# Serialising the Pool engine's constant fills in a raw-semaphore recommender kernel and renumbering the waits on them

A Trainium2 kernel in raw Bass, reviewed for correctness before it was run.

## The reference

~~~python
import numpy as np
import jax
import jax.numpy as jnp
def _softmax(x, axis=-1):
    return jax.nn.softmax(x, axis=axis)
def _gelu(x):
    return jax.nn.gelu(x, approximate=True)
def _silu(x):
    return jax.nn.silu(x)
def _sigmoid(x):
    return jax.nn.sigmoid(x)
def _layernorm(x, axis=-1, eps=1e-05):
    m = jnp.mean(x, axis=axis, keepdims=True)
    v = jnp.var(x, axis=axis, keepdims=True)
    return (x - m) / jnp.sqrt(v + eps)
def _scatter_add(tgt, idx, src, axis=0):
    return tgt.at[idx].add(src)
def _segment_sum(src, seg, n):
    return jax.ops.segment_sum(src, seg, n)
kernel_name = 'mk_rec_standalone_d1_rec_r8_082f31'
def setup_inputs(seed: int=0):
    np.random.seed(seed)
    _w = jnp.asarray
    def _rec_inputs():
        import jax
        import jax.numpy as jnp
        _rk = jax.random.key(seed)
        r_x = jax.random.randint(jax.random.fold_in(_rk, 1), (512, 10246), 0, 2, jnp.int32)
        return r_x
    r_x = _rec_inputs()
    def _L0_rec_setup():
        import jax, jax.numpy as jnp
        import numpy as np
        B = 2048
        D = 32
        def _mean_bag(multi_hot_f, W):
            out = multi_hot_f @ W.T
            return out / jnp.sum(multi_hot_f, axis=1, keepdims=True)
        key = jax.random.key(seed)
        ks = jax.random.split(key, 16)
        s = 0.02
        inp = {'x': jax.random.randint(ks[0], (B, 10246), 0, 2, dtype=jnp.int64) if jax.config.jax_enable_x64 else jax.random.randint(ks[0], (B, 10246), 0, 2, dtype=jnp.int32), 'emb_rate': jax.random.normal(ks[1], (6, D), jnp.float32) * s, 'W_genre': jax.random.normal(ks[2], (D, 25), jnp.float32) * s, 'W_director': jax.random.normal(ks[3], (D, 2186), jnp.float32) * s, 'W_actor': jax.random.normal(ks[4], (D, 8030), jnp.float32) * s, 'emb_gender': jax.random.normal(ks[5], (2, D), jnp.float32) * s, 'emb_age': jax.random.normal(ks[6], (7, D), jnp.float32) * s, 'emb_occ': jax.random.normal(ks[7], (21, D), jnp.float32) * s, 'emb_area': jax.random.normal(ks[8], (3402, D), jnp.float32) * s, 'W1': jax.random.normal(ks[9], (64, 8 * D), jnp.float32) * s, 'b1': jnp.zeros((64,), jnp.float32), 'W2': jax.random.normal(ks[10], (64, 64), jnp.float32) * s, 'b2': jnp.zeros((64,), jnp.float32), 'Wout': jax.random.normal(ks[11], (1, 64), jnp.float32) * s, 'bout': jnp.zeros((1,), jnp.float32)}
        return inp
    _L0_rec_all = _L0_rec_setup()
    _L0_rec_in = {k: v for k, v in _L0_rec_all.items() if k in ('emb_rate', 'W_genre', 'W_director', 'W_actor', 'emb_gender', 'emb_age', 'emb_occ', 'emb_area', 'W1', 'b1', 'W2', 'b2', 'Wout', 'bout')}
    del _L0_rec_all
    return {'r_x': r_x, 'L0_rec_emb_rate': _L0_rec_in['emb_rate'], 'L0_rec_W_genre': _L0_rec_in['W_genre'], 'L0_rec_W_director': _L0_rec_in['W_director'], 'L0_rec_W_actor': _L0_rec_in['W_actor'], 'L0_rec_emb_gender': _L0_rec_in['emb_gender'], 'L0_rec_emb_age': _L0_rec_in['emb_age'], 'L0_rec_emb_occ': _L0_rec_in['emb_occ'], 'L0_rec_emb_area': _L0_rec_in['emb_area'], 'L0_rec_W1': _L0_rec_in['W1'], 'L0_rec_b1': _L0_rec_in['b1'], 'L0_rec_W2': _L0_rec_in['W2'], 'L0_rec_b2': _L0_rec_in['b2'], 'L0_rec_Wout': _L0_rec_in['Wout'], 'L0_rec_bout': _L0_rec_in['bout']}
def reference(r_x, L0_rec_emb_rate, L0_rec_W_genre, L0_rec_W_director, L0_rec_W_actor, L0_rec_emb_gender, L0_rec_emb_age, L0_rec_emb_occ, L0_rec_emb_area, L0_rec_W1, L0_rec_b1, L0_rec_W2, L0_rec_b2, L0_rec_Wout, L0_rec_bout):
    import jax
    import jax.numpy as jnp
    def _L0_rec_ref(x, emb_rate, W_genre, W_director, W_actor, emb_gender, emb_age, emb_occ, emb_area, W1, b1, W2, b2, Wout, bout):
        import jax, jax.numpy as jnp
        import numpy as np
        B = 2048
        D = 32
        def _mean_bag(multi_hot_f, W):
            out = multi_hot_f @ W.T
            return out / jnp.sum(multi_hot_f, axis=1, keepdims=True)
        rate_idx = x[:, 0]
        genre = x[:, 1:26].astype(jnp.float32)
        director = x[:, 26:2212].astype(jnp.float32)
        actor = x[:, 2212:10242].astype(jnp.float32)
        gender_idx = x[:, 10242]
        age_idx = x[:, 10243]
        occ_idx = x[:, 10244]
        area_idx = x[:, 10245]
        item_emb = jnp.concatenate([emb_rate[rate_idx], _mean_bag(genre, W_genre), _mean_bag(director, W_director), _mean_bag(actor, W_actor)], axis=1)
        user_emb = jnp.concatenate([emb_gender[gender_idx], emb_age[age_idx], emb_occ[occ_idx], emb_area[area_idx]], axis=1)
        h = jnp.concatenate([item_emb, user_emb], axis=1)
        h = jax.nn.relu(h @ W1.T + b1)
        h = jax.nn.relu(h @ W2.T + b2)
        return h @ Wout.T + bout
    y = _L0_rec_ref(r_x, L0_rec_emb_rate, L0_rec_W_genre, L0_rec_W_director, L0_rec_W_actor, L0_rec_emb_gender, L0_rec_emb_age, L0_rec_emb_occ, L0_rec_emb_area, L0_rec_W1, L0_rec_b1, L0_rec_W2, L0_rec_b2, L0_rec_Wout, L0_rec_bout)
    return y
_drawn_inputs = setup_inputs
def setup_inputs(seed=0):
    import zlib
    import numpy as np
    out = dict(_drawn_inputs(seed))
    spreads = {'L0_rec_b1': (0.0, 0.1), 'L0_rec_b2': (0.0, 0.1)}
    factors = {'L0_rec_emb_rate': 5.955,
     'L0_rec_W_genre': 8.0,
     'L0_rec_W_director': 176.995,
     'L0_rec_W_actor': 200.0,
     'L0_rec_emb_gender': 3.702,
     'L0_rec_emb_age': 4.55,
     'L0_rec_emb_occ': 7.127,
     'L0_rec_emb_area': 6.097}
    for name, (base, spread) in spreads.items():
        noise = np.random.default_rng([zlib.crc32(name.encode()), seed]).standard_normal(out[name].shape)
        drawn = base * np.exp(spread * noise) if base else spread * noise
        out[name] = jnp.asarray(drawn.astype(out[name].dtype))
    for name, factor in factors.items():
        out[name] = (out[name] * factor).astype(out[name].dtype)
    return out
~~~

## The kernel before

This version failed with a data race:

~~~text
RaceCondition: Serialization hazard (Pool instruction with Q7 core 2 writing SBUF partitions 32-47 then Pool instruction with Q7 core 0 writing SBUF partitions 32-47): the earlier instruction is Pool instruction #9 and engine Pool is only synchronized with Pool instructions through #5 when the current instruction issues; two Q7 cores both reading, or both writing, the same 16 SBUF partitions at the same time can corrupt data and hang the Pool engine (seen on trn2 hardware). Make the Pool engine wait for the earlier instruction's completion before it issues the current one.
Earlier instruction:
I-142 :  PL Memset out=[dt.float32@actor_sum_set:[[512, 128], [1, 512]]] mode=Const constant=0 
Current instruction:
I-143 :  PL Memset out=[dt.float32@area_t_set+16384:[[512, 1], [1, 512]]] mode=Const constant=1065353216 
~~~

~~~python
import concourse.bass as bass
from concourse import mybir
from contextlib import ExitStack
P = 128
BATCH = 512
BLOCKS = BATCH // P
D = 32
HID = 64
BAG = D + 1
Z = HID + 1
GENRE, DIRECTOR, ACTOR = 25, 2186, 8030
AREA_ROWS = 3402
TABLES = (6, 2, 7, 21)
TROWS = sum(TABLES)
DIR_CHUNKS = DIRECTOR // P
DIR_REST = DIRECTOR - DIR_CHUNKS * P
ACT_CHUNKS = -(-ACTOR // P)
CHUNKS = 1 + DIR_CHUNKS + ACT_CHUNKS
GENRE_AT, TABLE_AT = 32, 64
GROUP = 4
SLOTS = 4
LOOPS = 4
LOOPED = LOOPS * SLOTS
TAIL = [4, 4, 4, 2, 1, 1]
assert 1 + GROUP * LOOPED + sum(TAIL) == CHUNKS
COLS = {}
_at = 0
for _name, _n in (("idx", 4), ("tables", P), ("w1_tables", HID), ("w1_area", HID), ("r_genre", Z),
                  ("r_director", Z), ("r_actor", Z), ("w2", HID), ("wout", HID), ("bout", 1)):
    COLS[_name] = (_at, _at + _n)
    _at += _n
PCOLS = _at
def build(nc, x_rows, area_index, weights, params, emb_area, out):
    fp32 = mybir.dt.float32
    int32 = mybir.dt.int32
    ALU = mybir.AluOpType
    ACT = mybir.ActivationFunctionType
    AX = mybir.AxisListType
    with ExitStack() as ctx:
        def sb(name, shape, dt=fp32):
            return ctx.enter_context(nc.sbuf_tensor(name, shape, dt))
        def pb(name, shape):
            return ctx.enter_context(nc.psum_tensor(name, shape, fp32))
        def sem(name):
            return ctx.enter_context(nc.semaphore(name))
        x = sb("x", [P, CHUNKS * BATCH], fp32)
        x_int = x[:, :].bitcast(int32)
        w = sb("w", [P, CHUNKS * BAG])
        par = sb("par", [P, PCOLS])
        ident = sb("ident", [P, P])
        area_raw = sb("area_raw", [P, BLOCKS], int32)
        area_clamped = sb("area_clamped", [P, BLOCKS])
        area_wrap = sb("area_wrap", [P, BLOCKS])
        area_row = sb("area_row", [P, BLOCKS], int32)
        area_emb = sb("area_emb", [P, BLOCKS * D])
        area_t = sb("area_t", [BAG, BATCH])
        clamped = sb("clamped", [P, BATCH])
        is_row = sb("is_row", [P, BATCH])
        onehot = sb("onehot", [P, BATCH])
        table_t = sb("table_t", [P, BATCH])
        genre_sum = sb("genre_sum", [BAG, BATCH])
        director_sum = sb("director_sum", [P, BATCH])
        actor_sum = sb("actor_sum", [P, BATCH])
        recip = sb("recip", [P, 3, BLOCKS])
        h1 = sb("h1", [P, BLOCKS, HID])
        h1_t = sb("h1_t", [Z, BATCH])
        scored = sb("scored", [P, BLOCKS, Z])
        y = sb("y", [P, BLOCKS])
        ps_actor = pb("ps_actor", [P, BATCH])
        ps_director = pb("ps_director", [P, BATCH])
        ps_genre = pb("ps_genre", [P, BATCH])
        ps_table = pb("ps_table", [P, BATCH])
        ps_area = pb("ps_area", [P, BATCH])
        ps_user = pb("ps_user", [P, BLOCKS, P])
        ps_z = pb("ps_z", [P, BLOCKS, P])
        ps_h = pb("ps_h", [P, BLOCKS, P])
        def col(name, rows=slice(0, P)):
            a, b = COLS[name]
            return par[rows, a:b]
        area_index_in = sem("area_index_in")
        params_in = sem("params_in")
        weights_in = [sem(f"weights_in{i}") for i in range(3)]
        x_in = [sem(f"x_in{s}") for s in range(SLOTS)]
        tail_in = [sem(f"tail_in{s}") for s in range(len(TAIL))]
        mixed_in = sem("mixed_in")
        x_float = sem("x_float")
        zeroed = sem("zeroed")
        ident_zero = sem("ident_zero")
        ident_ready = sem("ident_ready")
        area_step = sem("area_step")
        area_gathered = sem("area_gathered")
        hot_step = sem("hot_step")
        onehot_ready = sem("onehot_ready")
        table_picked = sem("table_picked")
        table_copied = sem("table_copied")
        area_turned = sem("area_turned")
        area_copied = sem("area_copied")
        user_done = sem("user_done")
        genre_done = sem("genre_done")
        genre_copied = sem("genre_copied")
        director_done = sem("director_done")
        director_copied = sem("director_copied")
        z_done = sem("z_done")
        z_used = sem("z_used")
        recip_done = sem("recip_done")
        h1_ready = sem("h1_ready")
        actor_done = sem("actor_done")
        actor_copied = sem("actor_copied")
        h1_turned = sem("h1_turned")
        h1_copied = sem("h1_copied")
        h2_done = sem("h2_done")
        score_step = sem("score_step")
        out_done = sem("out_done")
        tail_first = [1 + GROUP * LOOPED + sum(TAIL[:i]) for i in range(len(TAIL))]
        W_PARTS = [0, 1 + DIR_CHUNKS, 1 + DIR_CHUNKS + ACT_CHUNKS // 2, CHUNKS]
        block = ctx.enter_context(nc.Block())
        @block.sync
        def _(sync):
            sync.dma_start(x_int[:, 0:BATCH], x_rows[:, 0:BATCH]).then_inc(mixed_in, 16)
            for s in range(SLOTS):
                at = (1 + GROUP * s) * BATCH
                sync.dma_start(x_int[:, at:at + GROUP * BATCH],
                               x_rows[:, at:at + GROUP * BATCH]).then_inc(x_in[s], 16)
            with sync.Fori(1, LOOPS) as k:
                for s in range(SLOTS):
                    sync.wait_ge(x_in[s], k * 16)
                    at = k * (SLOTS * GROUP * BATCH) + (1 + GROUP * s) * BATCH
                    sync.dma_start(x_int[:, bass.ds(at, GROUP * BATCH)],
                                   x_rows[:, bass.ds(at, GROUP * BATCH)]).then_inc(x_in[s], 16)
            for i, n in enumerate(TAIL):
                if i < SLOTS:
                    sync.wait_ge(x_in[i], LOOPS * 16)
                at = tail_first[i] * BATCH
                sync.dma_start(x_int[:, at:at + n * BATCH],
                               x_rows[:, at:at + n * BATCH]).then_inc(tail_in[i], 16)
            sync.wait_ge(score_step, 2)
            sync.dma_start(out, y[:, :]).then_inc(out_done, 16)
            sync.wait_ge(out_done, 16)
        @block.scalar
        def _(act):
            act.dma_start(area_raw[:, :], area_index).then_inc(area_index_in, 16)
            act.dma_start(par[:, :], params).then_inc(params_in, 16)
            for i in range(3):
                a, b = W_PARTS[i] * BAG, W_PARTS[i + 1] * BAG
                act.dma_start(w[:, a:b], weights[:, a:b]).then_inc(weights_in[i], 16)
            act.wait_ge(table_picked, 1)
            nc.scalar.copy(table_t[:, :], ps_table[:, :]).then_inc(table_copied, 1)
            act.wait_ge(genre_done, 1)
            nc.scalar.copy(genre_sum[:, :], ps_genre[0:BAG, :]).then_inc(genre_copied, 1)
            act.wait_ge(area_turned, 1)
            nc.scalar.copy(area_t[0:D, :], ps_area[0:D, :]).then_inc(area_copied, 1)
            act.wait_ge(director_done, 1)
            act.wait_ge(zeroed, 1)
            nc.scalar.copy(director_sum[0:BAG, :], ps_director[0:BAG, :]).then_inc(director_copied, 1)
            nc.scalar.copy(director_sum[64:64 + BAG, :], ps_director[64:64 + BAG, :])\
                .then_inc(director_copied, 1)
            act.wait_ge(actor_done, 1)
            nc.scalar.copy(actor_sum[64:64 + BAG, :], ps_actor[64:64 + BAG, :]).then_inc(actor_copied, 1)
            act.wait_ge(h1_turned, 1)
            nc.scalar.activation(h1_t[0:HID, 0:2 * P], ps_h[0:HID, 0:2, :], ACT.Relu).then_inc(h1_copied, 1)
        @block.gpsimd
        def _(pool):
            pool.memset(ident[:, :], 0.0).then_inc(ident_zero, 1)
            pool.wait_ge(ident_zero, 1)
            pool.affine_select(out=ident[:, :], in_=ident[:, :], compare_op=ALU.not_equal, fill=1.0,
                               base=0, pattern=[[-1, P]], channel_multiplier=1).then_inc(ident_ready, 1)
            pool.memset(director_sum[:, :], 0.0)
            pool.memset(actor_sum[:, :], 0.0)
            pool.memset(area_t[D:D + 1, :], 1.0)
            pool.memset(h1_t[HID:HID + 1, :], 1.0).then_inc(zeroed, 1)
            pool.wait_ge(area_step, 3)
            for c in range(BLOCKS):
                pool.indirect_dma_start(area_emb[:, c * D:(c + 1) * D], None, emb_area,
                                        bass.IndirectOffsetOnAxis(ap=area_row[:, c:c + 1], axis=0))\
                    .then_inc(area_gathered, 16)
        @block.vector
        def _(dve):
            dve.wait_ge(area_index_in, 16)
            nc.vector.tensor_scalar(area_clamped[:, :], area_raw[:, :], float(-AREA_ROWS),
                                    float(AREA_ROWS - 1), ALU.max, ALU.min).then_inc(area_step, 1)
            dve.wait_ge(area_step, 1)
            nc.vector.tensor_scalar(area_wrap[:, :], area_clamped[:, :], 0.0, float(AREA_ROWS),
                                    ALU.is_lt, ALU.mult).then_inc(area_step, 1)
            dve.wait_ge(area_step, 2)
            nc.vector.tensor_tensor(area_row[:, :], area_clamped[:, :], area_wrap[:, :],
                                    ALU.add).then_inc(area_step, 1)
            dve.wait_ge(mixed_in, 16)
            nc.vector.tensor_copy(x[:, 0:BATCH], x_int[:, 0:BATCH]).then_inc(x_float, 1)
            dve.wait_ge(params_in, 16)
            dve.wait_ge(x_float, 1)
            rows = slice(TABLE_AT, TABLE_AT + TROWS)
            nc.vector.tensor_scalar(clamped[rows, :], x[rows, 0:BATCH], par[rows, 0:1], par[rows, 1:2],
                                    ALU.max, ALU.min).then_inc(hot_step, 1)
            dve.wait_ge(hot_step, 1)
            nc.vector.tensor_scalar(is_row[rows, :], clamped[rows, :], par[rows, 2:3], None,
                                    ALU.is_equal).then_inc(hot_step, 1)
            dve.wait_ge(hot_step, 2)
            nc.vector.scalar_tensor_tensor(onehot[rows, :], clamped[rows, :], par[rows, 3:4], is_row[rows, :],
                                           ALU.is_equal, ALU.add).then_inc(onehot_ready, 1)
            with dve.Fori(0, LOOPS) as k:
                for s in range(SLOTS):
                    dve.wait_ge(x_in[s], k * 16 + 16)
                    at = k * (SLOTS * GROUP * BATCH) + (1 + GROUP * s) * BATCH
                    nc.vector.tensor_copy(x[:, bass.ds(at, GROUP * BATCH)],
                                          x_int[:, bass.ds(at, GROUP * BATCH)]).then_inc(x_float, 1)
            dve.wait_ge(user_done, 1)
            nc.vector.tensor_copy(h1[:, :, :], ps_user[:, :, 0:HID]).then_inc(h1_ready, 1)
            def add_mean(bag):
                dve.wait_ge(z_done, bag + 1)
                nc.vector.reciprocal(recip[:, bag, :], ps_z[:, :, HID]).then_inc(recip_done, 1)
                dve.wait_ge(recip_done, bag + 1)
                dve.wait_ge(h1_ready, 1 + BLOCKS * bag)
                for c in range(BLOCKS):
                    nc.vector.scalar_tensor_tensor(h1[:, c, :], ps_z[:, c, 0:HID], recip[:, bag, c:c + 1],
                                                   h1[:, c, :], ALU.mult, ALU.add).then_inc(h1_ready, 1)
            add_mean(0)
            add_mean(1)
            for i, n in enumerate(TAIL):
                dve.wait_ge(tail_in[i], 16)
                at = tail_first[i] * BATCH
                nc.vector.tensor_copy(x[:, at:at + n * BATCH], x_int[:, at:at + n * BATCH]).then_inc(x_float, 1)
            nc.vector.tensor_copy(scored[:, :, HID], col("bout").to_broadcast([P, BLOCKS]))
            dve.wait_ge(actor_done, 1)
            dve.wait_ge(zeroed, 1)
            nc.vector.tensor_copy(actor_sum[0:BAG, :], ps_actor[0:BAG, :]).then_inc(actor_copied, 1)
            add_mean(2)
            dve.wait_ge(h1_turned, 2)
            nc.vector.tensor_scalar(h1_t[0:HID, 2 * P:4 * P], ps_h[0:HID, 2:4, :], 0.0, None,
                                    ALU.max).then_inc(h1_copied, 1)
            dve.wait_ge(h2_done, 1)
            nc.vector.scalar_tensor_tensor(
                scored[:, :, 0:HID], ps_user[:, :, 0:HID], 0.0,
                col("wout").rearrange("p (a n) -> p a n", a=1).to_broadcast([P, BLOCKS, HID]),
                ALU.max, ALU.mult).then_inc(score_step, 1)
            dve.wait_ge(score_step, 1)
            nc.vector.tensor_reduce(y[:, :], scored[:, :, :], AX.X, ALU.add).then_inc(score_step, 1)
        @block.tensor
        def _(pe):
            def x_chunk(c, rows=slice(0, P)):
                return x[rows, c * BATCH:(c + 1) * BATCH]
            def w_chunk(c, rows=slice(0, P)):
                return w[rows, c * BAG:(c + 1) * BAG]
            def bag_chunk(c):
                half = 64 * (c % 2)
                director = c <= DIR_CHUNKS
                ps = ps_director if director else ps_actor
                first = c == 1 if director else c <= DIR_CHUNKS + 2
                last = c > DIR_CHUNKS - 2 if director else c > CHUNKS - 3
                return nc.tensor.matmul(ps[half:half + BAG, :], w_chunk(c), x_chunk(c), start=first, stop=last)
            pe.wait_ge(weights_in[0], 16)
            pe.wait_ge(x_float, 1)
            rows = slice(GENRE_AT, GENRE_AT + 32)
            nc.tensor.matmul(ps_genre[0:BAG, :], w_chunk(0, rows), x_chunk(0, rows),
                             start=True, stop=True).then_inc(genre_done, 1)
            rows = slice(0, 32)
            nc.tensor.matmul(ps_director[0:BAG, :], w_chunk(0, rows), x_chunk(0, rows), start=True, stop=False)
            pe.wait_ge(onehot_ready, 1)
            pe.wait_ge(params_in, 16)
            rows = slice(TABLE_AT, TABLE_AT + TROWS)
            nc.tensor.matmul(ps_table[:, :], col("tables", rows), onehot[rows, :],
                             start=True, stop=True).then_inc(table_picked, 1)
            def user_part():
                pe.wait_ge(area_gathered, 16 * BLOCKS)
                pe.wait_ge(ident_ready, 1)
                for c in range(BLOCKS):
                    last = nc.tensor.transpose(ps_area[0:D, c * P:(c + 1) * P],
                                               area_emb[:, c * D:(c + 1) * D], ident[:, :])
                last.then_inc(area_turned, 1)
            def user_layer_one():
                pe.wait_ge(area_copied, 1)
                pe.wait_ge(zeroed, 1)
                pe.wait_ge(table_copied, 1)
                for c in range(BLOCKS):
                    cs = slice(c * P, (c + 1) * P)
                    nc.tensor.matmul(ps_user[:, c, 0:HID], area_t[:, cs], col("w1_area", slice(0, BAG)),
                                     start=True, stop=False)
                    last = nc.tensor.matmul(ps_user[:, c, 0:HID], table_t[:, cs], col("w1_tables"),
                                            start=False, stop=True)
                last.then_inc(user_done, 1)
            def bag_layer_one(sums, rows, r):
                for c in range(BLOCKS):
                    last = nc.tensor.matmul(ps_z[:, c, 0:Z], sums[rows, c * P:(c + 1) * P], col(r, rows),
                                            start=True, stop=True)
                last.then_inc(z_done, 1)
            chunk = 1
            for g, n in enumerate([GROUP] * LOOPED + TAIL):
                pe.wait_ge(x_float, g + 2)
                for c in range(chunk, chunk + n):
                    if c in W_PARTS[1:3]:
                        pe.wait_ge(weights_in[W_PARTS.index(c)], 16)
                    last = bag_chunk(c)
                    if c == DIR_CHUNKS:
                        last.then_inc(director_done, 1)
                chunk += n
                if g == 6:
                    user_part()
                if g == 8:
                    user_layer_one()
                if g == 10:
                    pe.wait_ge(genre_copied, 1)
                    bag_layer_one(genre_sum, slice(0, BAG), "r_genre")
                if g == 15:
                    pe.wait_ge(director_copied, 2)
                    pe.wait_ge(h1_ready, 1 + BLOCKS)
                    bag_layer_one(director_sum, slice(0, 64 + BAG), "r_director")
            last.then_inc(actor_done, 1)
            pe.wait_ge(actor_copied, 2)
            pe.wait_ge(h1_ready, 1 + 2 * BLOCKS)
            bag_layer_one(actor_sum, slice(0, 64 + BAG), "r_actor")
            for c in range(BLOCKS):
                pe.wait_ge(h1_ready, 1 + 2 * BLOCKS + c + 1)
                last = nc.tensor.transpose(ps_h[0:HID, c, :], h1[:, c, :], ident[:, :])
                if c % 2:
                    last.then_inc(h1_turned, 1)
            pe.wait_ge(h1_copied, 2)
            for c in range(BLOCKS):
                last = nc.tensor.matmul(ps_user[:, c, 0:HID], h1_t[:, c * P:(c + 1) * P], col("w2", slice(0, Z)),
                                        start=True, stop=True)
            last.then_inc(h2_done, 1)
def kernel(r_x, L0_rec_emb_rate, L0_rec_W_genre, L0_rec_W_director, L0_rec_W_actor, L0_rec_emb_gender,
           L0_rec_emb_age, L0_rec_emb_occ, L0_rec_emb_area, L0_rec_W1, L0_rec_b1, L0_rec_W2, L0_rec_b2,
           L0_rec_Wout, L0_rec_bout):
    import numpy as np
    import concourse.bacc as bacc
    from concourse import mybir
    from concourse.bass_utils import run_bass_kernel_spmd
    x = np.asarray(r_x)
    W1, W2 = np.asarray(L0_rec_W1), np.asarray(L0_rec_W2)
    xt = x.reshape(P, BLOCKS, x.shape[1]).transpose(2, 1, 0).reshape(x.shape[1], BATCH)
    d0, a0, u0 = 1 + GENRE, 1 + GENRE + DIRECTOR, 1 + GENRE + DIRECTOR + ACTOR
    rows = np.zeros((CHUNKS * P, BATCH), x.dtype)
    rows[0:DIR_REST] = xt[d0 + DIR_CHUNKS * P:a0]
    rows[GENRE_AT:GENRE_AT + GENRE] = xt[1:d0]
    at = TABLE_AT
    for n, source in zip(TABLES, (0, u0, u0 + 1, u0 + 2)):
        rows[at:at + n] = xt[source]
        at += n
    rows[P:P + DIR_CHUNKS * P] = xt[d0:d0 + DIR_CHUNKS * P]
    rows[P + DIR_CHUNKS * P:P + DIR_CHUNKS * P + ACTOR] = xt[a0:u0]
    x_rows = np.ascontiguousarray(rows.reshape(CHUNKS, P, BATCH).transpose(1, 0, 2)).reshape(P, CHUNKS * BATCH)
    wt = np.zeros((CHUNKS * P, BAG), W1.dtype)
    wt[:, D] = 1.0
    wd = np.asarray(L0_rec_W_director).T
    wt[0:DIR_REST, 0:D] = wd[DIR_CHUNKS * P:]
    wt[GENRE_AT:GENRE_AT + GENRE, 0:D] = np.asarray(L0_rec_W_genre).T
    wt[P:P + DIR_CHUNKS * P, 0:D] = wd[0:DIR_CHUNKS * P]
    wt[P + DIR_CHUNKS * P:P + DIR_CHUNKS * P + ACTOR, 0:D] = np.asarray(L0_rec_W_actor).T
    weights = np.ascontiguousarray(wt.reshape(CHUNKS, P, BAG).transpose(1, 0, 2)).reshape(P, CHUNKS * BAG)
    params = np.zeros((P, PCOLS), W1.dtype)
    def put(name, row, block):
        a = COLS[name][0]
        params[row:row + block.shape[0], a:a + block.shape[1]] = block
    tables = (L0_rec_emb_rate, L0_rec_emb_gender, L0_rec_emb_age, L0_rec_emb_occ)
    w1_at = (0, 4 * D, 5 * D, 6 * D)
    row = TABLE_AT
    for t, n in enumerate(TABLES):
        for j in range(n):
            params[row + j, 0:4] = (-n, n - 1, j, j - n)
        params[row:row + n, COLS["tables"][0] + t * D:COLS["tables"][0] + (t + 1) * D] = np.asarray(tables[t])
        put("w1_tables", t * D, W1[:, w1_at[t]:w1_at[t] + D].T)
        row += n
    put("w1_area", 0, W1[:, 7 * D:8 * D].T)
    put("w1_area", D, np.asarray(L0_rec_b1).reshape(1, HID))
    for name, block, halves in (("r_genre", 1, (0,)), ("r_director", 2, (0, 64)), ("r_actor", 3, (0, 64))):
        for half in halves:
            put(name, half, W1[:, block * D:(block + 1) * D].T)
            params[half + D, COLS[name][0] + HID] = 1.0
    put("w2", 0, W2.T)
    put("w2", HID, np.asarray(L0_rec_b2).reshape(1, HID))
    params[:, COLS["wout"][0]:COLS["wout"][1]] = np.asarray(L0_rec_Wout)
    params[:, COLS["bout"][0]] = np.asarray(L0_rec_bout)
    arrays = {
        "x_rows": x_rows,
        "area_index": np.ascontiguousarray(x[:, u0 + 3].reshape(P, BLOCKS)),
        "weights": weights,
        "params": params,
        "emb_area": np.ascontiguousarray(np.asarray(L0_rec_emb_area)),
    }
    nc = bacc.Bacc("TRN2", target_bir_lowering=False, num_devices=1)
    args = [nc.dram_tensor(name, a.shape, mybir.dt.from_np(a.dtype), kind="ExternalInput").ap()
            for name, a in arrays.items()]
    out = nc.dram_tensor("out", (P, BLOCKS), mybir.dt.float32, kind="ExternalOutput").ap()
    build(nc, *args, out)
    got = run_bass_kernel_spmd(nc, [arrays], core_ids=[0]).results[0]["out"]
    return got.reshape(BATCH, 1)
~~~

## The change

The kernel computes a recommender forward pass for 512 rows: multi-hot bags through PSUM accumulation, small tables through one-hot matmuls, the area table through an indirect DMA, then two dense layers and a score. The change makes the Pool engine wait for each constant fill (`director_sum`, `actor_sum`, the ones rows of `area_t` and `h1_t`) before it issues the next, so that two Q7 cores never write the same 16 partitions at once. The semaphore `zeroed` now counts 1 to 4, and each consumer waits for the count that covers the fills it depends on.

~~~diff
--- before.py
+++ after.py
@@ -149,9 +149,9 @@
             nc.scalar.copy(genre_sum[:, :], ps_genre[0:BAG, :]).then_inc(genre_copied, 1)
             act.wait_ge(area_turned, 1)
             nc.scalar.copy(area_t[0:D, :], ps_area[0:D, :]).then_inc(area_copied, 1)
             act.wait_ge(director_done, 1)
-            act.wait_ge(zeroed, 1)
+            act.wait_ge(zeroed, 2)
             nc.scalar.copy(director_sum[0:BAG, :], ps_director[0:BAG, :]).then_inc(director_copied, 1)
             nc.scalar.copy(director_sum[64:64 + BAG, :], ps_director[64:64 + BAG, :])\
                 .then_inc(director_copied, 1)
             act.wait_ge(actor_done, 1)
@@ -163,11 +163,14 @@
             pool.memset(ident[:, :], 0.0).then_inc(ident_zero, 1)
             pool.wait_ge(ident_zero, 1)
             pool.affine_select(out=ident[:, :], in_=ident[:, :], compare_op=ALU.not_equal, fill=1.0,
                                base=0, pattern=[[-1, P]], channel_multiplier=1).then_inc(ident_ready, 1)
-            pool.memset(director_sum[:, :], 0.0)
-            pool.memset(actor_sum[:, :], 0.0)
-            pool.memset(area_t[D:D + 1, :], 1.0)
+            pool.memset(director_sum[:, :], 0.0).then_inc(zeroed, 1)
+            pool.wait_ge(zeroed, 1)
+            pool.memset(actor_sum[:, :], 0.0).then_inc(zeroed, 1)
+            pool.wait_ge(zeroed, 2)
+            pool.memset(area_t[D:D + 1, :], 1.0).then_inc(zeroed, 1)
+            pool.wait_ge(zeroed, 3)
             pool.memset(h1_t[HID:HID + 1, :], 1.0).then_inc(zeroed, 1)
             pool.wait_ge(area_step, 3)
             for c in range(BLOCKS):
                 pool.indirect_dma_start(area_emb[:, c * D:(c + 1) * D], None, emb_area,
@@ -220,9 +223,9 @@
                 at = tail_first[i] * BATCH
                 nc.vector.tensor_copy(x[:, at:at + n * BATCH], x_int[:, at:at + n * BATCH]).then_inc(x_float, 1)
             nc.vector.tensor_copy(scored[:, :, HID], col("bout").to_broadcast([P, BLOCKS]))
             dve.wait_ge(actor_done, 1)
-            dve.wait_ge(zeroed, 1)
+            dve.wait_ge(zeroed, 2)
             nc.vector.tensor_copy(actor_sum[0:BAG, :], ps_actor[0:BAG, :]).then_inc(actor_copied, 1)
             add_mean(2)
             dve.wait_ge(h1_turned, 2)
             nc.vector.tensor_scalar(h1_t[0:HID, 2 * P:4 * P], ps_h[0:HID, 2:4, :], 0.0, None,
@@ -267,9 +270,9 @@
                                                area_emb[:, c * D:(c + 1) * D], ident[:, :])
                 last.then_inc(area_turned, 1)
             def user_layer_one():
                 pe.wait_ge(area_copied, 1)
-                pe.wait_ge(zeroed, 1)
+                pe.wait_ge(zeroed, 4)
                 pe.wait_ge(table_copied, 1)
                 for c in range(BLOCKS):
                     cs = slice(c * P, (c + 1) * P)
                     nc.tensor.matmul(ps_user[:, c, 0:HID], area_t[:, cs], col("w1_area", slice(0, BAG)),
~~~

## The check

The check is the build for the chip, then a run in the instruction-level simulator with its race detector on. The run must end, and the outputs must be finite and agree with the reference within bounds. The ways it can end:

A. it passes
B. a data race: two accesses to the same memory (SBUF, PSUM or DRAM) that nothing orders, a PSUM bank conflict among them
C. a semaphore race: a wait that different increments can meet, or an increment or clear that is not ordered with a wait and can change what the wait sees
D. deadlock or hang: instructions wait on each other for ever, whether the build finds the cycle, the simulator stops, or the run times out
E. NaN or inf turns up in an output or on the way
F. wrong values: finite, but they differ from the reference by more than the check allows
G. a read of memory that was never written or still holds another tile's data, or an access out of bounds
H. the build refuses the kernel: no space, an operand or instruction that the hardware rules do not allow, or a check of the builder such as low-precision accumulation
I. the chip stops the program with an error

## The review, before the run

**Changed code.** Pool alone increments `zeroed`, once per fill, with its own waits for 1, 2 and 3 between the fills.
- The reported pair is closed: `pool.wait_ge(zeroed, 2)` stands between the `actor_sum` fill and the fill at partition 32.
- ACT and DVE wait for 2, which covers both 128-partition fills before `director_sum` and `actor_sum` are overwritten.
- PE waits for 4 before it reads `area_t`; `h1_t` and the zero rows 33–63 of both sums are read later still.
- `affine_select` and the first two fills each cover all 128 partitions, so each core stays on its own slice.
- No Pool wait depends on another engine until `area_step`, which DVE reaches early. The chain cannot hang.

**Semaphore counts.**
- `x_in[s]`: one DMA before the loop and three in it reach 64. Sync waits `k * 16` before each reissue, DVE waits `k * 16 + 16`, and the tail waits 64.
- `x_float`: 1 + 16 + 6 = 23; PE's last wait is 21 + 2 = 23.
- `h1_ready`: 1, 5, 9, 13; PE waits 5, 9, then 10 to 13.
- `z_done` reaches 3, `area_gathered` 64, and `actor_copied` and `h1_copied` 2 each.
- At g = 15 PE needs `x_float` 17, `director_copied` 2 and `h1_ready` 5, none of which needs later PE work.

**Space and accumulation.** SBUF use is about 200.6 KB per partition, below the usable limit. PSUM is eight tensors of one bank each. The bag halves write partitions 0–32 and 64–96, which are disjoint quadrant pairs, so their start flags do not clear each other. Each `ps_user` block finishes before the next start.

**Reuse and layout.** `ps_z` is rewritten only after `h1_ready` 5 and 9, and `ps_user` only after `h1_copied` 2. Weight parts are awaited at chunks 18 and 49. The host packing, the item order p*4+block, and the bias and count rows agree with the reference. No unwritten bytes are read: `onehot` is read only in rows 64–99, and column 64 of `scored` is filled.

**PSUM banks with two engines.** `ps_actor` is read by ACT at partitions 64–96 and by DVE at 0–32, so the quadrants differ and this is safe.

`ps_h` has no such separation. `pb("ps_h", [P, BLOCKS, P])` is 4 × 128 × 4 = 2048 bytes, exactly one bank. All four transposes write `ps_h[0:HID, c, :]`, that is quadrants 0 and 1. `if c % 2: last.then_inc(h1_turned, 1)` releases ACT after block 1, and ACT reads `ps_h[0:HID, 0:2, :]`. PE then writes blocks 2 and 3 after waiting only for `h1_ready` 12 and 13, which come from DVE. Nothing makes PE wait for ACT's read.

The two overlap in time as well. ACT's 256-column PSUM read takes about (172 + 256) / 1.2 ≈ 357 ns, while DVE needs only a 64-column operation to release the next transpose.

DVE's read of `ps_h[0:HID, 2:4, :]` after `h1_turned` 2 is also unordered with ACT's read of the same bank and quadrants. The columns are disjoint, but the PSUM page of the Trainium skill says accesses by two engines collide per bank × quadrant even at different addresses, reads against reads included.

The earlier run stopped at a Pool fill near the start, so nothing shows that this late section was ever exercised. It deserves the least trust. A fix would release ACT only after the last transpose and order the ACT and DVE reads, or give each half its own bank.

**Numerics.** The matmuls are fp32, the counts are exact integers, and there is one reciprocal per bag. Wrong values are unlikely.

Chances: A 0.19, B 0.73, C 0.02, D 0.01, E 0.01, F 0.01, G 0.01, H 0.01, I 0.01.

Forecast: B

## The result

The version failed with a data race.

~~~text
PsumBankConflict: PSUM bank conflict (core 0): Activation READ(ps_h) and the earlier PE WRITE(ps_h) both use PSUM bank 7, partitions 0-31, and nothing orders them: the earlier instruction is PE instruction #110 and engine Activation is only synchronized with PE instructions through #109. Two engines may not access one 2048-byte PSUM bank within the same 32-partition quadrant at the same time, reads included and whether or not their bytes overlap (here partitions 0-63 on PE and 0-63 on Activation): the bank is one single-ported RAM per partition and the hardware does not arbitrate. On trn2 the NEFF runs to completion and NRT reports TRAINIUM_NC_ERROR_TYPE_PSUM_COLLISION (NRT_EXEC_COMPLETED_WITH_ERR, code 1004), a colliding read can return corrupted data and a colliding Activation or DVE write is mostly dropped; measured for every pairing of a PE write, an Activation read or write and a DVE read or write in one block, clean across quadrants and across banks. Order the two with a semaphore wait, or put them on different banks. (neuron-cc's scheduler fences such pairs, in a pass concourse does not run; Tile serializes the accesses to each PSUM bank.)
Prior Instruction I-423 :  PE Matmult wait:S[h1_ready]>=12 out=[dt.float32@ps_h_set+256:[[512, 64], [1, 128]]] in=[dt.float32@ident_set:[[128, 128], [1, 128]], dt.float32@h1_set+128:[[256, 128], [1, 64]]] start_tensor_calc=True stop_tensor_calc=True is_transpose=True tile_size=(128, 64) tile_position=(0, 0) 
Current Instruction I-133 : ACT Activation wait:S[h1_turned]>=1 out=[dt.float32@h1_t_set:[[512, 64], [1, 256]]] in=[dt.float32@ps_h_set:[[512, 64], [1, 256]], 0, 1, 0] func=ActivationFunctionType.Relu  update:S[h1_copied]++1
~~~

## The repair

A later version passed the same check. Against the failing version:

~~~diff
--- before.py
+++ after.py
@@ -73,7 +73,7 @@
         ps_area = pb("ps_area", [P, BATCH])
         ps_user = pb("ps_user", [P, BLOCKS, P])
         ps_z = pb("ps_z", [P, BLOCKS, P])
-        ps_h = pb("ps_h", [P, BLOCKS, P])
+        ps_h = [pb("ps_h", [P, 2, P]), ps_genre[:, 0:2 * P].rearrange("p (c n) -> p c n", c=2)]
         def col(name, rows=slice(0, P)):
             a, b = COLS[name]
             return par[rows, a:b]
@@ -157,7 +157,7 @@
             act.wait_ge(actor_done, 1)
             nc.scalar.copy(actor_sum[64:64 + BAG, :], ps_actor[64:64 + BAG, :]).then_inc(actor_copied, 1)
             act.wait_ge(h1_turned, 1)
-            nc.scalar.activation(h1_t[0:HID, 0:2 * P], ps_h[0:HID, 0:2, :], ACT.Relu).then_inc(h1_copied, 1)
+            nc.scalar.activation(h1_t[0:HID, 0:2 * P], ps_h[0][0:HID, :, :], ACT.Relu).then_inc(h1_copied, 1)
         @block.gpsimd
         def _(pool):
             pool.memset(ident[:, :], 0.0).then_inc(ident_zero, 1)
@@ -228,7 +228,7 @@
             nc.vector.tensor_copy(actor_sum[0:BAG, :], ps_actor[0:BAG, :]).then_inc(actor_copied, 1)
             add_mean(2)
             dve.wait_ge(h1_turned, 2)
-            nc.vector.tensor_scalar(h1_t[0:HID, 2 * P:4 * P], ps_h[0:HID, 2:4, :], 0.0, None,
+            nc.vector.tensor_scalar(h1_t[0:HID, 2 * P:4 * P], ps_h[1][0:HID, :, :], 0.0, None,
                                     ALU.max).then_inc(h1_copied, 1)
             dve.wait_ge(h2_done, 1)
             nc.vector.scalar_tensor_tensor(
@@ -312,7 +312,7 @@
             bag_layer_one(actor_sum, slice(0, 64 + BAG), "r_actor")
             for c in range(BLOCKS):
                 pe.wait_ge(h1_ready, 1 + 2 * BLOCKS + c + 1)
-                last = nc.tensor.transpose(ps_h[0:HID, c, :], h1[:, c, :], ident[:, :])
+                last = nc.tensor.transpose(ps_h[c // 2][0:HID, c % 2, :], h1[:, c, :], ident[:, :])
                 if c % 2:
                     last.then_inc(h1_turned, 1)
             pe.wait_ge(h1_copied, 2)
~~~

## Which parts matter

Each of these was run through the same check:

- only the part of the repair at lines 160 to 160 (from `nc.scalar.activation(h1_t[0:HID, 0:2 * P], ps_h[0:HID, 0:2, :], ACT.Re`) of the failing version: was refused by the build ("IndexError: too many indices for AP: access pattern is 2-dimensional, but 3 were indexed /   line 386, in kernel: build(nc, *args, out) /   line 139, in build: @block.scalar")
- only the part of the repair at lines 231 to 231 (from `nc.vector.tensor_scalar(h1_t[0:HID, 2 * P:4 * P], ps_h[0:HID, 2:4, :],`) of the failing version: was refused by the build ("IndexError: too many indices for AP: access pattern is 2-dimensional, but 3 were indexed /   line 386, in kernel: build(nc, *args, out) /   line 179, in build: @block.vector")
- only the part of the repair at lines 315 to 315 (from `last = nc.tensor.transpose(ps_h[0:HID, c, :], h1[:, c, :], ident[:, :]`) of the failing version: was refused by the build ("IndexError: too many indices for AP: access pattern is 2-dimensional, but 3 were indexed /   line 386, in kernel: build(nc, *args, out) /   line 240, in build: @block.tensor")
- the repair without its part at lines 76 to 76 (from `ps_h = pb("ps_h", [P, BLOCKS, P])`) of the failing version: was refused by the build ("IndexError: too many indices for AP: access pattern is 2-dimensional, but 3 were indexed /   line 386, in kernel: build(nc, *args, out) /   line 139, in build: @block.scalar")

## Why

`ps_h = pb("ps_h", [P, BLOCKS, P])` holds 4 × 128 fp32 values per partition. That is 2048 bytes, one whole PSUM bank, and the tool calls it bank 7. The four layer-one transposes all write `ps_h[0:HID, c, :]`, partitions 0–63 of that bank. `if c % 2: last.then_inc(h1_turned, 1)` signals after block 1 and again after block 3.

The message names the pair exactly.
- The PE instruction waits for `S[h1_ready]>=12`. The code waits for `1 + 2 * BLOCKS + c + 1` = 10 + c, so this is c = 2. Its output offset of 256 = 2 × 128 agrees.
- The ACT instruction is the Relu that waits for `S[h1_turned]>=1`. That increment sits on the transpose of c = 1.

So ACT is known to follow PE #109, the c = 1 transpose, and #110 is the c = 2 transpose. PE issues it as soon as DVE raises `h1_ready` to 12. Nothing in PE's stream waits for ACT's read until `pe.wait_ge(h1_copied, 2)`, after all four transposes. ACT reads columns 0–255 while PE may write columns 256–383 of the same bank and partitions. The bytes are disjoint, but the bank rule goes by bank and 32-partition quadrant.

The change under review did not create this. The `ps_h` lines are the same in the earlier version, whose run stopped first at the Pool fills. The renumbered `zeroed` waits play no part in this message.

The repair splits the buffer. `ps_h[0]` remains a PSUM tensor of its own, for blocks 0 and 1. `ps_h[1]` is a view of the first 256 columns of `ps_genre`, for blocks 2 and 3. The transpose line with `ps_h[c // 2]` sends PE's later writes to the other bank, so after the first `h1_turned` nothing writes the bank that ACT reads. This adds no order but separates the accesses by placement, so it cures the fault and does not merely silence the check.

It also separates ACT's read from DVE's read of the second half, which shared the bank before. Reusing `ps_genre` is safe: its one reader is ACT's copy to `genre_sum`, and PE passed `pe.wait_ge(genre_copied, 1)` at g == 10, long before these transposes.

The four hunks form one change of interface. Each of the three lines that use `ps_h` alone, and the repair without line 76, was refused with an `IndexError`, because `ps_h[0]` on the old tensor is a 2-D pattern. None of those runs reached the race detector, so they show that the lines belong together but do not weigh them against each other. By reading, line 76 and the transpose line remove the conflict, and the ACT and DVE lines only follow the new shape.

The evidence does not settle whether the ACT and DVE reads would have been reported next. Making ACT wait for `h1_turned` 2 would order it after PE but leave those two reads unordered (not run).

## On a chip

Yes, it can do harm: the tool message and the PSUM page of the Trainium skill say that two engines on one bank and quadrant at the same time raise `PSUM_COLLISION`, the run ends with status 1004, and a colliding read can return wrong data. Harm needs the two accesses to meet in time, and no chip run of this kernel is shown.

## The review in hindsight

The review forecast the right letter and the right pair. The deciding step was sizing `ps_h` as "4 × 128 × 4 = 2048 bytes, exactly one bank" and then asking what PE waits for after the first `h1_turned`: only `h1_ready` 12 and 13, "which come from DVE". It contrasted this with `ps_actor`, where the two readers sit in different quadrants, so the bank rule was applied by quadrant and not by address.

It also did not take the deliberate Pool fix as proof of the rest, noting that the earlier run "stopped at a Pool fill near the start". One of its suggested fixes, a bank for each half, is what the repair does.

One small flaw: "The two overlap in time as well" is stated as fact but is an estimate from cycle formulas. The message rests on missing order alone and confirms no overlap.

## What to carry to other kernels

When a PSUM buffer is handed over in pieces, compute whether the pieces share a 2048-byte bank and a 32-partition quadrant. If they do, a semaphore after the first piece does not let a second engine read while the producer fills the next one, even though the bytes are disjoint. Put the pieces in different banks, or make the producer wait for the reader, and then check every remaining pair of engines on one bank and quadrant, reads against reads included. After a fix for a fault that stopped a run early, check the later sections afresh, since that run says nothing of them.
